# A change to a kernel

A Trainium2 kernel in raw Bass. Each change is traced through the code before it is run; then its result is given, and at the end why.

## The inputs

From the reference program:

~~~python
kernel_name = 'mk_audio_tower_d1_tok_audfeat2048_r4_5f5965'
~~~

The reference program's inputs, by name, type and shape:

~~~text
x: float32 [64, 250, 64]
L0_tok_W: float32 [1024, 512]
L0_tok_b: float32 [512]
L0_tok_g1: float32 [1024]
L0_tok_b1: float32 [1024]
L0_tok_g2: float32 [512]
L0_tok_b2: float32 [512]
L0_attn_Wq: float32 [512, 512]
L0_attn_Wk: float32 [512, 512]
L0_attn_Wv: float32 [512, 512]
L0_attn_Wo: float32 [512, 512]
L0_attn_gamma: float32 [32]
L0_attn_beta: float32 [32]
L0_ffn_gate_w: float32 [64, 512]
L0_ffn_w_gate: float32 [64, 512, 352]
L0_ffn_w_up: float32 [64, 512, 352]
L0_ffn_w_down: float32 [64, 352, 512]
L0_ffn_sw_gate: float32 [512, 704]
L0_ffn_sw_up: float32 [512, 704]
L0_ffn_sw_down: float32 [704, 512]
~~~

## The kernel

This version passes the check below. Parts that the changes do not touch are left out, as marked.

~~~python
from contextlib import ExitStack
import concourse.bass as bass
from concourse import mybir
ALU = mybir.AluOpType
ACT = mybir.ActivationFunctionType
AX = mybir.AxisListType
F32 = mybir.dt.float32
F16 = mybir.dt.float16
U32 = mybir.dt.uint32
P = 128
SEQ = 15
TILE = 8 * SEQ
EPS_TOK, EPS = 1e-6, 1e-5
TOP = 6
CAP = 64
BANK = 512
def build(nc, x, w_tok, b_tok, g1, b1, g2, b2, wq_t, wk_t, wv_t, wo_t, gamma, beta, gate_t,
          w_gate, w_up, w_down, sw_gate, sw_up, sw_down, out):
    TOK, IN = x.shape
    HID = w_tok.shape[1]
    TILES = TOK // TILE
    KI, KH = IN // P, HID // P
    D = gamma.shape[0]
    HEADS = HID // D
    E, _, I = w_gate.shape
    IC = [(c * P, min(P, I - c * P)) for c in range(-(-I // P))]
    SI = sw_gate.shape[1]
    ROW = HID + E
    ALL = TOK + CAP
    EPAIRS = E // 2
    ROUND = 4
    ROUNDS = EPAIRS // ROUND
    SPAN = 32
    SH = SI // 2
    HC = [(c * P, min(P, SH - c * P)) for c in range(-(-SH // P))]
    assert ROUNDS == TILES and SH <= BANK
    table = nc.dram_tensor("table", [ALL, ROW], F32).ap()
    ctx = ExitStack()
    with ctx:
        def sb(name, shape, dt=F32):
            return ctx.enter_context(nc.sbuf_tensor(name, shape, dt))
        start = {}
        def sem(name, first=0):
            s = ctx.enter_context(nc.semaphore(name))
            start[name] = first
            return s
        def done(eng, s, n, each=1):
            eng.wait_ge(s, (n + 1) * each + start[s.name])
        def reusable(eng, s, n, depth):
            assert start[s.name] >= depth
            eng.wait_ge(s, n + 1 + start[s.name] - depth)
        def held(eng, s, value, carrier):
            eng.wait_ge(s, value)
            eng.sem_inc(carrier, 1)
        bank = [ctx.enter_context(nc.psum_tensor(f"bank{i}", [P, BANK], F32)) for i in range(8)]
        h_mem = sb("H", [P, TILES * HID])
        H = h_mem[0:TILE, :].rearrange("p (t n) -> p t n", t=TILES)
        X2T = sb("X2T", [P, KH, TOK])
        logits = sb("logits", [TILE, TILES, E])
        ident = sb("ident", [P, P])
        FULL = I // P
        GU = 2 * KH * I
        WD = 2 * len(IC) * HID
        def slot_of(gate, up, down, rest):
            return ([g.rearrange("p (c i) -> p c i", c=KH) for g in gate],
                    [u.rearrange("p (c i) -> p c i", c=KH) for u in up],
                    [d.rearrange("p (c n) -> p c n", c=FULL) for d in down],
                    rest.rearrange("p (e n) -> p e n", e=2))
        def ring_slot(t):
            d, gu = FULL * HID, KH * I
            return slot_of([t[:, WD + h * gu:WD + (h + 1) * gu] for h in range(2)],
                           [t[:, WD + GU + h * gu:WD + GU + (h + 1) * gu] for h in range(2)],
                           [t[:, h * d:(h + 1) * d] for h in range(2)], t[:, 2 * d:WD])
        RING = 2 * GU + WD
        ring0 = sb("ring0", [P, RING])
        WORDS = KI * HID + 4 * KH * HID
        wmem = sb("wmem", [P, WORDS])
        wt = wmem[:, 0:KI * HID].rearrange("p (c n) -> p c n", c=KI)
        def attn_w(i):
            a = KI * HID + i * KH * HID
            return wmem[:, a:a + KH * HID].rearrange("p (c n) -> p c n", c=KH)
        wq, wk, wv, wo = (attn_w(i) for i in range(4))
        assert KH * SI <= KI * HID and KH * SI + 2 * len(HC) * HID <= 3 * KH * HID
        swg = wmem[:, 0:KH * SI].rearrange("p (c n) -> p c n", c=KH)
        swu = wmem[:, KI * HID:KI * HID + KH * SI].rearrange("p (c n) -> p c n", c=KH)
# ... lines 86 to 89 left out
        WORK = 21300
        work = sb("work", [P, WORK])
        ring1 = work[:, WORK - RING:WORK]
        def carve(part, words):
            a = work_words[part]
            work_words[part] += words
            assert work_words[part] <= WORK - (2 * GU if part == 0 else RING), (part, work_words)
            return work[:, a:a + words]
        oh = carve(0, CAP * E // 2).bitcast(F16).rearrange("p (h s a) -> p h s a", h=2, s=CAP)
        slot_no = carve(0, CAP * EPAIRS // 2).bitcast(F16).rearrange("p (s a) -> p s a", s=CAP)
        listed = carve(0, 2 * BANK)
        b2r = carve(0, HID)
        g2r = carve(0, HID)
        b_row = carve(0, HID)
        oT = carve(0, KH * TILE).rearrange("p (c q) -> p c q", c=KH)
        x2_now = oT
        x2 = carve(0, HID).rearrange("p (c q) -> p c q", c=KH)
        vv = carve(0, HID)
        att = carve(0, KH * 4 * TILE).rearrange("p (g n) -> p g n", g=KH)
        xT = att[:, 0:2, :].rearrange("p g (c q) -> p (g c) q", c=4)
        DENSE_EARLY = work_words[0]
        aT = carve(0, KH * TILE).rearrange("p (c q) -> p c q", c=KH)
        kT = aT
        qB = carve(0, KH * 4 * TILE).rearrange("p (g j q) -> p g j q", g=KH, j=4)
        xin = carve(0, IN).rearrange("p (c q) -> p c q", c=KI)
        a_n = carve(0, HID).rearrange("p (c q) -> p c q", c=KH)
        qk = carve(0, 2 * HID)
        sq = carve(0, 2 * HID)
        zi = sq[:, 0:KH * TILE]
        zeros = ring1[:, RING - 2 * HID:RING]
        xg = [carve(2, ROW) for _ in range(ROUND)]
        xgT = [carve(2, KH * P).rearrange("p (c q) -> p c q", c=KH) for _ in range(2)]
        act = [carve(2, I) for _ in range(2)]
        hT = [carve(2, len(IC) * P).rearrange("p (c q) -> p c q", c=len(IC)) for _ in range(2)]
        ys = [carve(2, HID) for _ in range(ROUND)]
        work_words[2] = max(work_words[2], DENSE_EARLY)
        s_x = carve(2, KH * TILE).rearrange("p (c q) -> p c q", c=KH)
        s_a = carve(2, SI).rearrange("p (a n) -> p a n", a=2)
        s_hT = carve(2, 2 * len(HC) * TILE).rearrange("p (c q) -> p c q", q=TILE)
        s_y = carve(2, HID)
        gu, d = KH * I, FULL * HID
        wo_at = KI * HID + 3 * KH * HID
        sw_end = KH * SI
        assert GU + d <= TILES * HID and gu <= KH * HID and sw_end + 2 * HID <= KI * HID
        assert ROW * ROUND + KH * P * 2 + 2 * I + 2 * len(IC) * P + HID * ROUND + gu <= DENSE_EARLY
        assert work_words[2] + d <= WORK - RING
# ... lines 136 to 157 left out
        FAR = 1024.0
        CHOICE_FLOOR = -87.3
# ... lines 160 to 167 left out
        before = sb("before", [TILE, E], F16)
# ... lines 169 to 190 left out
        carry_v = sem("carry_v")
        consts = sem("consts")
        consts_v = sem("consts_v")
        x_st = sem("x_st"); x_mv = sem("x_mv"); x_sd = sem("x_sd"); x_rs = sem("x_rs")
# ... lines 195 to 211 left out
        qk_ok = sem("qk_ok")
        qk_tp = sem("qk_tp", 2)
        k_ev = sem("k_ev", 2)
        q_ev = sem("q_ev", 2)
        s_mm = sem("s_mm", 4)
        s_sq = sem("s_sq", 4)
        s_ok = sem("s_ok")
        pv_mm = sem("pv_mm", 1)
        z_add = sem("z_add"); z_inv = sem("z_inv")
# ... lines 221 to 242 left out
        PIECES = 7
# ... lines 244 to 271 left out
        def tile_rows(a, t, c):
            return a[bass.ds(t * TILE, TILE), :].rearrange("t (c q) -> t c q", c=c)
        gamma_row = gamma.rearrange("(a d) -> a d", a=1)
        beta_row = beta.rearrange("(a d) -> a d", a=1)
        def piece(sp, i, k, pair):
            gate, up, down, rest = wslot[i]
            if k < 4:
                w, src, h = ((gate, w_gate), (up, w_up))[k // 2] + (k % 2,)
                to, of = w[h], src[bass.ds(2 * pair + h, 1)].rearrange("e (p c) i -> p (e c) i", p=P)
            elif k < 6:
                to = down[k - 4]
                of = w_down[bass.ds(2 * pair + k - 4, 1), 0:FULL * P, :].rearrange("e (c p) n -> p (e c) n", p=P)
            else:
                to = rest[0:I - FULL * P]
                of = w_down[bass.ds(2 * pair, 2), FULL * P:I, :].rearrange("e p n -> p e n")
            sp.dma_start(to, of).then_inc(w_in[i][k], 16)
        def load_pair(sp, i, pair):
            for k in range(PIECES):
                piece(sp, i, k, pair)
        AHEAD = 3
        def slot_no_of(pair):
            if pair < 3:
                return pair, 0
            return (pair - 1) % 2, (pair - 1) // 2 if pair % 2 else (pair - 2) // 2
        def load_again(sp, slot, pieces, pair, turn_no, freed_by=None):
            for k in pieces:
                if k in (0, 2, 4):
                    done(sp, (g_mm, None, u_mm, None, y_mm)[k], pair - 2 if freed_by is None else freed_by)
                if k < AHEAD:
                    sp.wait_ge(w_in[slot][PIECES - AHEAD + k], 16 * turn_no)
                elif isinstance(pair, int) and pair == EPAIRS - 1 and k >= 4:
                    sp.wait_ge(w_in[1 - slot][k], 16 * turn_no)
                else:
                    j, n = (slot, turn_no) if k < 4 else (1 - slot, turn_no + slot)
                    sp.wait_ge(w_in[j][k - AHEAD], 16 * n + 16)
                piece(sp, slot, k, pair)
        def heads(v):
            return v[0:TILE, :].rearrange("p (h d) -> p h d", d=D)
        def bcast_head(r):
            return r[:, :].unsqueeze(1).to_broadcast([TILE, HEADS, D])
        def per_head(s):
            return s.unsqueeze(2).to_broadcast([TILE, 2 * HEADS, D])
        RT_MASK, RT_PLACE, RT_ONE_HOT, RT_STEPS = 8, 9, 11, 12
        RT_CHOICE = 3
        LISTED = 5
        ZEROED = 16 * (2 + ALL // (2 * P))
        block = ctx.enter_context(nc.Block())
        @block.sync
        def _(sp):
# ... lines 321 to 333 left out
            sp.dma_start(xin[0:TILE], tile_rows(x, 1, KI)).then_inc(x_in, 16)
            for w, s in ((wq, wq_t), (wk, wk_t), (wv, wv_t)):
                sp.dma_start(w, s.rearrange("(p c) n -> p c n", p=P)).then_inc(w_qkv_in, 16)
            sp.dma_start(wo, wo_t.rearrange("(c p) n -> p c n", p=P)).then_inc(w_o_in, 16)
            sp.dma_start(gt[:, :, :], gate_t.rearrange("(p c) n -> p c n", p=P)).then_inc(w_o_in, 16)
            load_pair(sp, 0, 0)
            def dense_turn(t, more):
                if more:
                    done(sp, x_tp, t + 1)
                    sp.dma_start(xin[0:TILE], tile_rows(x, t + 2, KI)).then_inc(x_in, 16)
                done(sp, r_add, t)
                sp.dma_start(out[bass.ds(t * TILE, TILE), :].rearrange("t (a n) -> t a n", a=1),
                             H[:, bass.ds(t, 1), :]).then_inc(h_out, 16)
                done(sp, x2_ok, t)
                sp.dma_start(table[bass.ds(t * TILE, TILE), 0:HID].rearrange("t (c q) -> t c q", c=KH),
                             x2[0:TILE]).then_inc(x2_out, 16)
            dense_turn(0, True)
            sp.wait_ge(zero_out, ZEROED)
            for k in range(4):
                piece(sp, 1, k, 1)
            with sp.Fori(1, TILES - 2) as t:
                dense_turn(t, True)
            done(sp, h_mm, TILES - 1)
            sp.dma_start(swg, sw_gate.rearrange("(p c) n -> p c n", p=P)).then_inc(sw_in, 16)
# ... lines 358 to 391 left out
            sp.wait_ge(merged, 16)
        @block.gpsimd
        def _(pool):
            def pool_done(s, n):
                held(pool, s, n + 1 + start[s.name], carry_p)
            for s in (added_all, s_added):
                pool.sem_inc(s, start[s.name])
            nc.gpsimd.memset(ident[:, :], 0.0)
            nc.gpsimd.memset(seen[:, :], 1.0)
            nc.gpsimd.memset(upper[:, :], 1.0).then_inc(consts, 1)
            pool.wait_ge(consts, 1)
            nc.gpsimd.affine_select(out=ident[:, :], in_=ident[:, :], compare_op=ALU.not_equal, fill=1.0,
                                    base=0, pattern=[[-1, P]], channel_multiplier=1).then_inc(consts, 1)
            nc.gpsimd.affine_select(out=upper[:, :], in_=upper[:, :], compare_op=ALU.is_gt, fill=0.0,
                                    base=0, pattern=[[1, TILE]], channel_multiplier=-1).then_inc(consts, 1)
            v = seen[:, :].rearrange("k (b i) -> k b i", i=SEQ)
            for n, (pat, base, cm) in enumerate((([[-SEQ, TILE // SEQ], [0, SEQ]], 0, 1),
                                                 ([[SEQ, TILE // SEQ], [0, SEQ]], SEQ - 1, -1),
                                                 ([[SEQ, TILE // SEQ], [1, SEQ]], 0, -1))):
                nc.gpsimd.affine_select(out=v, in_=v, compare_op=ALU.is_ge, fill=0.0, base=base,
                                        pattern=pat, channel_multiplier=cm).then_inc(consts, 1)
                pool.wait_ge(consts, 4 + n)
            nc.gpsimd.iota(expert_no[:, :], pattern=[[1, E]], base=0, channel_multiplier=0,
                           allow_small_or_imprecise_dtypes=True)
            nc.gpsimd.iota(token_no[:, :], pattern=[[0, SPAN]], base=1, channel_multiplier=1,
                           allow_small_or_imprecise_dtypes=True)
            nc.gpsimd.iota(empty_row[:, :], pattern=[[0, 1]], base=TOK + 1, channel_multiplier=1,
                           allow_small_or_imprecise_dtypes=True)
            nc.gpsimd.iota(slot_no[0:TILE], pattern=[[1, CAP], [0, EPAIRS]], base=-int(FAR), channel_multiplier=0,
                           allow_small_or_imprecise_dtypes=True)
            nc.gpsimd.memset(before[:, :], 0.0)
            nc.gpsimd.memset(listed, 0.0)
            nc.gpsimd.memset(qB, 0.0).then_inc(consts, 1)
            pool.wait_ge(rows_in, 80)
            def add_beta(t):
                for b in range(2):
                    pool_done(qk_g, 2 * t + b)
                    half = qk[0:TILE, b * HID:(b + 1) * HID].rearrange("p (h d) -> p h d", d=D)
                    nc.gpsimd.tensor_tensor(half, half, bcast_head(bet), ALU.add).then_inc(qk_b, 1)
            def mask_scores(t):
                for g in range(KH):
                    pool_done(s_sq, t * KH + g)
                    v4 = att[0:TILE, g, :].rearrange("p (j q) -> p j q", j=4)
                    nc.gpsimd.tensor_tensor(v4, v4, seen[:, :].unsqueeze(1).to_broadcast([TILE, 4, TILE]),
                                            ALU.mult).then_inc(s_ok, 1)
            pool.wait_ge(w_o_in, 32)
            nc.gpsimd.memset(zeros, 0.0).then_inc(mem_zero, 1)
            pool.wait_ge(mem_zero, 1)
            pool.dma_start(table[TOK:ALL, :], zeros[0:CAP, 0:ROW]).then_inc(zero_out, 16)
            pool.dma_start(out[TOK:ALL, :], zeros[0:CAP, 0:HID]).then_inc(zero_out, 16)
            for a in range(ALL, 2 * ALL, 2 * P):
                pool.dma_start(out[a:a + 2 * P, :].rearrange("(p r) n -> p (r n)", p=P), zeros).then_inc(zero_out, 16)
            add_beta(0)
            with pool.Fori(0, TILES - 1) as t:
                mask_scores(t)
                add_beta(t + 1)
            mask_scores(TILES - 1)
            def gather(q, pair):
                pool_done(list_cp, pair)
                nc.gpsimd.indirect_dma_start(
                    out=xg[q], out_offset=None, in_=table,
                    in_offset=bass.IndirectOffsetOnAxis(ap=list_in[:, q:q + 1], axis=0),
                    bounds_check=ALL - 1, oob_is_err=True).then_inc(xg_in[q], 16)
            def gather_again(q, pair):
                pool_done(xg_tp, pair - ROUND)
                pool_done(w_cp, pair - ROUND)
                gather(q, pair)
            def add_shared(t, pairs):
                pool_done(sy_ev, t)
                pool.dma_start(out[bass.ds(t * TILE, TILE), :], s_y[0:TILE, :], accum_op=ALU.add).then_inc(added, 16)
                held(pool, added, 16 * (pairs + t) + 16, carry_p)
                pool.sem_inc(s_added, 1)
            def expert_turn(q, pair, r, more):
                first = isinstance(pair, int) and r == 0
                shared = q == ROUND - 1 and not first
                if shared:
                    add_shared(r, pair)
                tiles = 1 if first else r + shared
                pool_done(y_ev, pair)
                pool_done(list_out_cp, pair)
                nc.gpsimd.indirect_dma_start(
                    out=out, out_offset=bass.IndirectOffsetOnAxis(ap=list_out[:, q:q + 1], axis=0),
                    in_=ys[q], in_offset=None, bounds_check=2 * ALL - 1, oob_is_err=True,
                    compute_op=ALU.add).then_inc(added, 16)
                if more:
# ... lines 477 to 487 left out
            for q in range(ROUND):
                expert_turn(q, q, 0, True)
            with pool.Fori(1, ROUNDS - 2) as r:
                for q in range(ROUND):
                    expert_turn(q, ROUND * r + q, r, True)
            for pair in range(EPAIRS - 2 * ROUND, EPAIRS):
                expert_turn(pair % ROUND, pair, pair // ROUND, pair + ROUND + 1 < EPAIRS)
# ... lines 495 to 499 left out
        def _(act_):
            for s in (k_ev, s_sq, lg_ev, x2T_ev, silu, xg_ev, y_ev, shT_ev, sy_ev):
                act_.sem_inc(s, start[s.name])
            def by_chunk(b, n=KH):
                return b[:, 0:n * TILE].rearrange("p (c q) -> p c q", c=n)
            def root(k, before, after, t, e):
                done(act_, before, t)
                nc.scalar.activation(sd[:, k:k + 1], mv[:, k, 1:2], ACT.Sqrt, bias=e[0:TILE, 0:1])\
                    .then_inc(after, 1)
            def patches_turned(t):
                done(act_, x_tp, t)
                reusable(act_, h_mm, t, 1)
                for c in range(KI):
                    ins = nc.scalar.activation(xT[:, c, :], by_chunk(bank[4 + c // 4])[:, c % 4, :], ACT.Identity,
                                               bias=b1c[:, c:c + 1], scale=g1c[:, c:c + 1])
                ins.then_inc(x_ev, 1)
            def a_turned(t):
                done(act_, a_tp, t)
                reusable(act_, qkv_mm, 3 * t + 2, 3)
                nc.scalar.copy(aT, by_chunk(bank[3])).then_inc(a_ev, 1)
            def v_taken(t):
                done(act_, qkv_mm, 3 * t + 2)
                if not isinstance(t, int) or t:
                    done(act_, pv_mm, t - 1)
                nc.scalar.copy(vv[0:TILE, :], bank[6][0:TILE, :]).then_inc(v_ev, 1)
            def qk_squared(t):
                done(act_, qk_c, t)
                reusable(act_, qk_v, t, 1)
                nc.scalar.activation(sq[0:TILE, :], qk[0:TILE, :], ACT.Square).then_inc(qk_sq, 1)
            def qk_root(t):
                done(act_, qk_v, t)
                nc.scalar.activation(hsd[:, :], hvar[:, :], ACT.Sqrt, bias=eps[0:TILE, 0:1], scale=1.0 / D)\
                    .then_inc(qk_sd, 1)
            def k_turned(t):
                done(act_, qk_tp, 2 * t)
                reusable(act_, s_mm, 4 * t + 3, 4)
                for b in range(2, 4):
                    nc.scalar.copy(qB[D * b:D * b + D, :, b, :], by_chunk(bank[0])[D * b:D * b + D])
                done(act_, qk_tp, 2 * t + 1)
                nc.scalar.copy(kT, by_chunk(bank[1])).then_inc(k_ev, 1)
            def scores_squared(t, groups):
                for g in groups:
                    done(act_, s_mm, t * KH + g)
                    nc.scalar.activation(att[0:TILE, g, :], bank[4 + g % 3][0:TILE, 0:4 * TILE],
                                         ACT.Square, scale=float(D) ** -0.5).then_inc(s_sq, 1)
            def x2_turned(t):
                done(act_, x2_tp, t)
                reusable(act_, lg_mm, t, 1)
                nc.scalar.copy(x2_now, by_chunk(bank[3])).then_inc(x2_ev, 1)
            def x2_kept(t):
                nc.scalar.copy(X2T[:, :, bass.ds(t * TILE, TILE)], by_chunk(bank[3])).then_inc(x2T_ev, 1)
            def logits_taken(t):
                done(act_, lg_mm, t)
                nc.scalar.copy(logits_now[:, :], bank[3][0:TILE, 0:E]).then_inc(lg_ev, 1)
            def dense_turn(t, first=False, last=False, more=True):
                k_turned(t)
                if not first:
                    x2_turned(t - 1)
                    x2_kept(t - 1)
                scores_squared(t, (0,))
                if not last:
                    root(1, h_mv, h_sd, t + 1, eps_tok)
                scores_squared(t, (1, 2, 3))
                if not first:
                    logits_taken(t - 1)
                if not last:
                    root(2, a_mv, a_sd, t + 1, eps)
                    a_turned(t + 1)
                if more:
                    root(0, x_mv, x_sd, t + 2, eps_tok)
                if not last:
                    v_taken(t + 1)
                if more:
                    patches_turned(t + 2)
                if not last:
                    qk_squared(t + 1)
                    qk_root(t + 1)
# ... lines 577 to 589 left out
            qk_root(0)
            dense_turn(0, first=True)
            with act_.Fori(1, TILES - 2) as t:
                dense_turn(t)
            dense_turn(TILES - 2, more=False)
            dense_turn(TILES - 1, last=True, more=False)
            x2_turned(TILES - 1)
            x2_kept(TILES - 1)
# ... lines 598 to 600 left out
            def turned(q, pair):
                done(act_, xg_tp, pair)
                reusable(act_, u_mm, pair, 2)
                nc.scalar.copy(xgT[q % 2], bank[2][:, :].rearrange("p (c q) -> p c q", c=KH)).then_inc(xg_ev, 1)
            def gated(q, pair):
                done(act_, g_mm, pair)
                reusable(act_, h_tp, pair, 2)
                nc.scalar.activation(act[q % 2], bank[0][:, 0:I], ACT.Silu).then_inc(silu, 1)
            def result(q, pair):
                done(act_, y_mm, pair)
                reusable(act_, added_all, pair, ROUND)
                nc.scalar.copy(ys[q], bank[4][:, :]).then_inc(y_ev, 1)
            def s_gated(t, h):
                done(act_, sgu_mm, 2 * t + h)
                reusable(act_, sh_tp, 2 * t + h, 2)
                nc.scalar.activation(s_a[0:TILE, h, :], bank[5][0:TILE, 0:SH], ACT.Silu).then_inc(s_silu, 1)
            def s_turned(t, h):
                done(act_, sh_tp, 2 * t + h)
                reusable(act_, sy_mm, t, 1)
                full = SH // P
                c = h * len(HC)
                nc.scalar.copy(s_hT[:, c:c + full, :],
                               bank[7][:, 0:full * TILE].rearrange("p (c q) -> p c q", q=TILE))
                nc.scalar.copy(s_hT[0:SH - full * P, c + full, :],
                               bank[7][0:SH - full * P, full * TILE:(full + 1) * TILE]).then_inc(shT_ev, 1)
            def s_result(t):
                done(act_, sy_mm, t)
                reusable(act_, s_added, t, 1)
                nc.scalar.copy(s_y[0:TILE, :], bank[5][0:TILE, :]).then_inc(sy_ev, 1)
            def expert_turn(q, p, r):
                if not isinstance(p, int) or p + 1 < EPAIRS:
                    gated(q + 1, p + 1)
                first = isinstance(p, int) and r == 0
                if q == ROUND - 1 and not first:
                    s_result(r)
                if not isinstance(p, int) or p + 2 < EPAIRS:
# ... lines 637 to 663 left out
        def _(v):
            for s in (h_add, qk_v, q_ev, o_ok, list_add, h_ok, hT_ev):
                v.sem_inc(s, start[s.name])
            nc.vector.memset(eps_tok[:, :], EPS_TOK)
# ... lines 668 to 670 left out
            def patch_stats(t):
                held(v, x_in, 16 * t + 16, carry_v)
                for b in range(2):
                    ins = nc.vector.bn_stats(st_x[:, b, :], xin[0:TILE, b * KI // 2:(b + 1) * KI // 2, :]
                                             .rearrange("p c q -> p (c q)"))
                ins.then_inc(x_st, 1)
                held(v, x_st, t + 1, carry_v)
                nc.vector.bn_aggr(mv[:, 0, :], st_x[:, :, :].rearrange("p a b -> p (a b)")).then_inc(x_mv, 1)
            def norm_stats(k, t, s_in, s_st, s_mv):
                held(v, s_in, t + 1 + start[s_in.name], carry_v)
                nc.vector.bn_stats(st_h[:, k - 1, :], H[:, bass.ds(t, 1), :].rearrange("p a n -> p (a n)"))\
                    .then_inc(s_st, 1)
                held(v, s_st, t + 1, carry_v)
                nc.vector.bn_aggr(mv[:, k, :], st_h[:, k - 1, :]).then_inc(s_mv, 1)
            def inverse(k, t, s_sd, s_rs):
                done(v, s_sd, t)
                nc.vector.reciprocal(rs[:, k:k + 1], sd[:, k:k + 1]).then_inc(s_rs, 1)
                done(v, s_rs, t)
            def normed(k, to, of):
                return nc.vector.tensor_scalar(to, of, mv[:, k, 0:1], rs[:, k:k + 1], ALU.subtract, ALU.mult)
            def patch_norm(t):
                inverse(0, t, x_sd, x_rs)
                normed(0, xin[0:TILE], xin[0:TILE]).then_inc(x_n, 1)
            def chunks(view):
                return view.rearrange("p a (q c) -> p (a c) q", c=KH)
            def token_row(t):
                done(v, h_mm, t)
                row = H[:, bass.ds(t, 1), :]
                nc.vector.tensor_tensor(row, bank[2][0:TILE, :].unsqueeze(1), b_row[0:TILE, :].unsqueeze(1),
                                        ALU.add).then_inc(h_add, 1)
            def token_norm(t):
                row = H[:, bass.ds(t, 1), :]
                norm_stats(1, t, h_add, h_st, h_mv)
                done(v, h_mv, t)
                nc.vector.scalar_tensor_tensor(row, row, mv[:, 1, 0:1], g2r[0:TILE, :].unsqueeze(1),
                                               ALU.subtract, ALU.mult).then_inc(h_g, 1)
                inverse(1, t, h_sd, h_rs)
                done(v, h_g, t)
                nc.vector.scalar_tensor_tensor(row, row, rs[:, 1:2], b2r[0:TILE, :].unsqueeze(1),
                                               ALU.mult, ALU.add).then_inc(h_b, 1)
                norm_stats(2, t, h_b, a_st, a_mv)
                inverse(2, t, a_sd, a_rs)
                reusable(v, a_tp, t, 1)
                normed(2, a_n[0:TILE], chunks(row)).then_inc(a_ok, 1)
            def q_turned(t):
                done(v, qk_tp, 2 * t)
                reusable(v, s_mm, 4 * t + 3, 4)
                for b in range(2):
                    ins = nc.vector.tensor_copy(qB[D * b:D * b + D, :, b, :],
                                                bank[0][D * b:D * b + D, 0:4 * TILE].rearrange("p (g q) -> p g q", g=KH))
                ins.then_inc(q_ev, 1)
            def divided(t):
                done(v, pv_mm, t)
                reusable(v, o_ok, t, 1)
                nc.vector.tensor_scalar(zi, bank[2][:, 0:4 * TILE], EPS, None, ALU.add).then_inc(z_add, 1)
                done(v, z_add, t)
                nc.vector.reciprocal(zi, zi).then_inc(z_inv, 1)
                done(v, z_inv, t)
                reusable(v, o_mm, t, 1)
                nc.vector.tensor_tensor(oT.rearrange("p c q -> p (c q)"), bank[7][:, 0:4 * TILE], zi, ALU.mult)\
                    .then_inc(o_ok, 1)
            def by_gamma(t, b):
                done(v, qkv_mm, 3 * t + b)
                reusable(v, qk_tp, 2 * t + b, 2)
                nc.vector.tensor_tensor(
                    qk[0:TILE, b * HID:(b + 1) * HID].rearrange("p (h d) -> p h d", d=D),
                    bank[4 + b][0:TILE, :].rearrange("p (h d) -> p h d", d=D),
                    gam[:, :].unsqueeze(1).to_broadcast([TILE, HEADS, D]), ALU.mult).then_inc(qk_g, 1)
            def qk_centred(t):
                done(v, qk_b, 2 * t + 1)
                nc.vector.tensor_reduce(hsum[:, :], heads(qk), AX.X, ALU.add).then_inc(qk_s, 1)
                done(v, qk_s, t)
                nc.vector.tensor_scalar(hsum[:, :], hsum[:, :], 1.0 / D, None, ALU.mult).then_inc(qk_m, 1)
                done(v, qk_m, t)
                nc.vector.tensor_tensor(heads(qk), heads(qk), per_head(hsum[:, :]), ALU.subtract).then_inc(qk_c, 1)
            def qk_variance(t):
                done(v, qk_sq, t)
                nc.vector.tensor_reduce(hvar[:, :], heads(sq), AX.X, ALU.add).then_inc(qk_v, 1)
            def qk_scaled(t):
                done(v, qk_sd, t)
                nc.vector.reciprocal(hsd[:, :], hsd[:, :]).then_inc(qk_r, 1)
                done(v, qk_r, t)
                nc.vector.tensor_tensor(heads(qk), heads(qk), per_head(hsd[:, :]), ALU.mult).then_inc(qk_ok, 1)
            def residual(t):
                done(v, o_mm, t)
                row = H[:, bass.ds(t, 1), :]
                nc.vector.tensor_tensor(row, bank[3][0:TILE, :].unsqueeze(1), row, ALU.add).then_inc(r_add, 1)
                norm_stats(3, t, r_add, r_st, r_mv)
            def x2_norm(t):
                inverse(3, t, r_sd, r_rs)
                reusable(v, x2_tp, t, 1)
                if not isinstance(t, int) or t:
                    v.wait_ge(x2_out, 16 * t)
                normed(3, x2[0:TILE], chunks(H[:, bass.ds(t, 1), :])).then_inc(x2_ok, 1)
            def routed(t, n):
                return RT_STEPS * t + n
# ... lines 767 to 799 left out
            def route_list(t):
                done(v, idx_mm, t)
                for b in range(2):
                    part = listed[:, b * BANK:(b + 1) * BANK]
                    ins = nc.vector.tensor_tensor(part, part, bank[b][:, :], ALU.add)
                ins.then_inc(list_add, 1)
                nc.vector.tensor_scalar(token_no[:, :], token_no[:, :], float(TILE), None, ALU.add).then_inc(rt, 1)
            def columns(t):
                done(v, s_mm, TILES * KH - 1)
                nc.vector.tensor_copy(s_x, X2T[:, :, bass.ds(t * TILE, TILE)]).then_inc(sx_cp, 1)
            def s_gated(t, h):
                done(v, s_silu, 2 * t + h)
                nc.vector.tensor_tensor(s_a[0:TILE, h, :], s_a[0:TILE, h, :], bank[6][0:TILE, 0:SH], ALU.mult)\
                    .then_inc(sh_ok, 1)
            def dense_turn(t, first=False, last=False, more=True):
                q_turned(t)
                if not last:
                    token_row(t + 1)
                    token_norm(t + 1)
                if not first:
                    route_mask(t - 1)
                if last:
                    columns(0)
                divided(t)
                if more:
                    patch_stats(t + 2)
                if not last:
                    by_gamma(t + 1, 0)
                if more:
# ... lines 829 to 842 left out
            patch_stats(0)
            v.wait_ge(consts, 2)
            for h in range(2):
                nc.vector.memset(out_half[CAP * h:CAP * h + CAP, :], float(h * ALL - 1))
# ... lines 847 to 857 left out
            qk_scaled(0)
            v.wait_ge(consts, 7)
            nc.vector.tensor_scalar(empty_row[CAP:P, :], empty_row[CAP:P, :], float(-CAP), None, ALU.add)
            dense_turn(0, first=True)
# ... lines 862 to 892 left out
            def take_list(q, pair):
                nc.vector.tensor_copy(list_in[:, q:q + 1], row_in[:, bass.ds(pair, 1)]).then_inc(list_cp, 1)
# ... lines 895 to 909 left out
            def turned(q, pair):
                i = q % 2
                done(v, h_tp, pair)
                reusable(v, y_mm, pair, 2)
                full = I // P
                nc.vector.tensor_copy(hT[i][:, 0:full, :], bank[3][:, 0:full * P].rearrange("p (c q) -> p c q", c=full))
                nc.vector.tensor_copy(hT[i][0:I - full * P, full, :], bank[3][0:I - full * P, full * P:(full + 1) * P])\
                    .then_inc(hT_ev, 1)
                reusable(v, added_all, pair, ROUND)
                nc.vector.tensor_copy(list_out[:, q:q + 1], row_out[:, bass.ds(pair, 1)]).then_inc(list_out_cp, 1)
            def expert_turn(q, p, r):
                looped = not isinstance(p, int)
                turned(q, p)
                if looped or p + 1 < EPAIRS:
                    gated((q + 1) % ROUND, p + 1, r + (q + 1) // ROUND, looped or p + 1 + ROUND < EPAIRS)
                if q < 2 and (looped or r > 0):
                    s_gated(r, q)
                if q == 1 and (looped or 0 < r < TILES - 1):
                    columns(r + 1)
            for q in range(ROUND):
                take_list(q, q)
            s_gated(0, 1)
            columns(1)
            gated(0, 0, 0, True)
            for q in range(ROUND):
                expert_turn(q, q, 0)
# ... lines 936 to 941 left out
        def _(pe):
            for s in (h_mm, a_tp, qkv_mm, qk_tp, s_mm, pv_mm, o_mm, x2_tp, lg_mm, idx_mm, xg_tp,
                      g_mm, u_mm, h_tp, y_mm, sh_tp, sy_mm):
                pe.sem_inc(s, start[s.name])
            id_t = ident[0:TILE, 0:TILE]
            def turned(b, of, n=KH):
                for c in range(n):
                    ins = pe.transpose(b[:, c * TILE:(c + 1) * TILE], of[0:TILE, c, :], id_t)
                return ins
            def product(b, of, w, n=KH, cols=HID):
                for c in range(n):
                    ins = pe.matmul(b[0:TILE, 0:cols], of[:, c, :], w[:, c, :], start=(c == 0), stop=(c == n - 1))
                return ins
            def patches(t):
                done(pe, x_n, t)
                for b in range(2):
                    if not isinstance(t, int) or t >= 2:
                        done(pe, qk_g, 2 * (t - 1) + b)
                    ins = turned(bank[4 + b], xin[:, 4 * b:4 * b + 4])
                ins.then_inc(x_tp, 1)
            def tokens(t, chunks=(0, KI)):
                if chunks[0] == 0:
                    done(pe, x_ev, t)
                    reusable(pe, h_add, t, 1)
                    if not isinstance(t, int) or t >= 2:
                        done(pe, o_ok, t - 2)
                for c in range(*chunks):
                    ins = pe.matmul(bank[2][0:TILE, :], xT[:, c, :], wt[:, c, :], start=(c == 0), stop=(c == KI - 1),
                                    skip_group_check=True)
                if chunks[1] == KI:
                    ins.then_inc(h_mm, 1)
            def a_columns(t):
                done(pe, a_ok, t)
                reusable(pe, lg_ev, t, 2)
                turned(bank[3], a_n).then_inc(a_tp, 1)
            def routed(t, n):
                return RT_STEPS * t + n
            def queue_places(t):
                pe.wait_ge(rt, routed(t, RT_MASK))
                if not isinstance(t, int) or t + 1 < TILES:
                    done(pe, o_ok, t + 1)
                pe.matmul(bank[7][0:TILE, 0:E], upper[:, :], mask[:, :], start=True, stop=False)
                pe.matmul(bank[7][0:TILE, 0:E], ones_b[:, :], before[:, :], start=False, stop=True)\
                    .then_inc(place_mm, 1)
            def slot_lists(t):
                pe.wait_ge(rt, routed(t, RT_ONE_HOT))
                for b in range(2):
                    for g in range(P // SPAN):
                        first = SPAN * (g % 2) + SPAN // 2 * b
                        ins = pe.matmul(bank[b][SPAN * g:SPAN * g + SPAN, :], token_no[:, :],
                                        oh[0:TILE, g // 2, first:first + SPAN // 2, :].rearrange("p s a -> p (s a)"),
                                        start=True, stop=True, skip_group_check=True, tile_position=(0, SPAN * g))
                ins.then_inc(idx_mm, 1)
            def qkv(t, route=None):
                done(pe, a_ev, t)
                reusable(pe, s_sq, t * KH + 3, 4)
                for b, w in enumerate((wq, wk, wv)):
                    product(bank[4 + b], aT, w).then_inc(qkv_mm, 1)
                    if b == 1 and route is not None:
                        queue_places(route)
            def qk_columns(t):
                done(pe, qk_ok, t)
                if not isinstance(t, int) or t >= 2:
                    done(pe, list_add, t - 2)
                turned(bank[0], qk[:, 0:HID].rearrange("p (c q) -> p c q", c=KH)).then_inc(qk_tp, 1)
                turned(bank[1], qk[:, HID:2 * HID].rearrange("p (c q) -> p c q", c=KH)).then_inc(qk_tp, 1)
            def scores(t):
                done(pe, q_ev, t)
                done(pe, k_ev, t)
                done(pe, v_ev, t)
                for g in range(KH):
                    if g == 3:
                        done(pe, s_sq, t * KH)
                    pe.matmul(bank[4 + g % 3][0:TILE, 0:4 * TILE], kT[:, g, :],
                              qB[:, g, :, :].rearrange("p j q -> p (j q)"), start=True, stop=True)\
                        .then_inc(s_mm, 1)
            def heads_sums(t, last):
                reusable(pe, o_ok, t, 1)
                if not last:
                    done(pe, h_add, t + 1)
                for g in range(KH):
                    if g == KH - 1 and not last:
                        a_columns(t + 1)
                    done(pe, s_ok, t * KH + g)
                    cols = slice(g * TILE, (g + 1) * TILE)
                    for b in range(4):
                        h = 4 * g + b
                        rhs = att[0:TILE, g, b * TILE:(b + 1) * TILE]
                        pe.matmul(bank[7][D * b:D * b + D, cols], vv[0:TILE, h * D:(h + 1) * D], rhs,
                                  start=(g == 0), stop=True, skip_group_check=True, tile_position=(0, D * b))
                        ins = pe.matmul(bank[2][D * b:D * b + D, cols], ones[:, :], rhs,
                                        start=(g == 0), stop=True, skip_group_check=True,
                                        tile_position=(0, D * b))
                ins.then_inc(pv_mm, 1)
            def attention_out(t, last):
                done(pe, o_ok, t)
                if last:
                    done(pe, lg_ev, t - 1)
                product(bank[3], oT, wo).then_inc(o_mm, 1)
            def x2_columns(t):
                done(pe, x2_ok, t)
                turned(bank[3], x2).then_inc(x2_tp, 1)
            def gate_logits(t):
                done(pe, x2_ev, t)
                done(pe, x2T_ev, t)
                product(bank[3], x2_now, gt, cols=E).then_inc(lg_mm, 1)
            def s_gate_up(t, h):
                if h == 0:
                    done(pe, sx_cp, t)
                    reusable(pe, sy_ev, t, 1)
                else:
                    done(pe, sh_ok, 2 * t)
                for b, w in ((5, swg), (6, swu)):
                    for c in range(KH):
                        ins = pe.matmul(bank[b][0:TILE, 0:SH], s_x[:, c, :], w[:, c, h * SH:(h + 1) * SH],
                                        start=(c == 0), stop=(c == KH - 1))
                ins.then_inc(sgu_mm, 1)
            def s_inner(t, h):
                done(pe, sh_ok, 2 * t + h)
                reusable(pe, shT_ev, 2 * t + h, 1)
                for c, (a, w) in enumerate(HC):
                    ins = pe.transpose(bank[7][0:w, c * TILE:(c + 1) * TILE], s_a[0:TILE, h, a:a + w], id_t)
                ins.then_inc(sh_tp, 1)
            def s_down(t, h):
                done(pe, shT_ev, 2 * t + h)
                for c, (a, w) in enumerate(HC):
                    k = h * len(HC) + c
                    ins = pe.matmul(bank[5][0:TILE, :], s_hT[0:w, k, :], swd[0:w, k, :],
                                    start=(k == 0), stop=(k == 2 * len(HC) - 1))
                if h:
                    ins.then_inc(sy_mm, 1)
            def dense_turn(t, first=False, last=False, more=True):
                if not first and not last:
                    tokens(t + 1, (0, KI - 1))
                qk_columns(t)
                if not first and not last:
                    tokens(t + 1, (KI - 1, KI))
                if not first:
                    x2_columns(t - 1)
                scores(t)
                if not first:
                    gate_logits(t - 1)
                heads_sums(t, last)
                if not last:
                    qkv(t + 1, None if first else t - 1)
                    if more:
                        patches(t + 2)
                    attention_out(t, last)
                    if not first:
                        slot_lists(t - 1)
                else:
                    done(pe, s_sq, TILES * KH - 1)
                    pe.wait_ge(sw_in, 96)
                    s_gate_up(0, 0)
                    attention_out(t, last)
                    queue_places(t - 1)
                    slot_lists(t - 1)
            pe.wait_ge(consts, 2)
            patches(0)
            pe.wait_ge(w_tok_in[0], 16)
# ... lines 1102 to 1111 left out
            tokens(1, (KI // 2, KI))
            dense_turn(0, first=True)
            with pe.Fori(1, TILES - 2) as t:
                dense_turn(t)
            dense_turn(TILES - 2, more=False)
            dense_turn(TILES - 1, last=True)
            x2_columns(TILES - 1)
            gate_logits(TILES - 1)
            queue_places(TILES - 1)
            slot_lists(TILES - 1)
            def rows(q, pair, r):
                pe.wait_ge(xg_in[q], 16 * r + 16)
                reusable(pe, xg_ev, pair, 1)
                for c in range(KH):
                    ins = pe.transpose(bank[2][:, c * P:(c + 1) * P], xg[q][:, c * P:(c + 1) * P], ident[:, :])
                ins.then_inc(xg_tp, 1)
# ... lines 1128 to 1140 left out
            def inner(q, pair):
                done(pe, h_ok, pair)
                reusable(pe, hT_ev, pair, 1)
                for c, (a, w) in enumerate(IC):
                    ins = pe.transpose(bank[3][0:w, c * P:(c + 1) * P], act[q % 2][:, a:a + w], ident[:, :])
                ins.then_inc(h_tp, 1)
            def down(q, pair, slot, turn_no):
# ... lines 1148 to 1152 left out
                reusable(pe, y_ev, pair, 1)
                for c, (a, w) in enumerate(IC):
                    for h in range(2):
                        of = whole[h][:, c, :] if c < FULL else rest[0:w, h, :]
# ... lines 1157 to 1159 left out
            def expert_turn(q, p, r):
# ... lines 1161 to 1163 left out
                elif p + 1 < EPAIRS:
                    gate_up(q + 1, p + 1, *slot_no_of(p + 1))
                if q == ROUND - 1 and (looped or r > 0):
                    s_down(r, 1)
                inner(q, p)
                if looped or p + 2 < EPAIRS:
                    rows((q + 2) % ROUND, p + 2, r + (q + 2) // ROUND)
                if q < ROUND - 1 and (looped or r > 0):
                    if q == 0:
                        s_gate_up(r, 0)
# ... lines 1174 to 1185 left out
            pe.wait_ge(ls, LISTED)
            rows(0, 0, 0)
            s_inner(0, 1)
            gate_up(0, 0, 0, 0)
            rows(1, 1, 0)
            s_down(0, 0)
            s_down(0, 1)
            for q in range(ROUND):
                expert_turn(q, q, 0)
            with pe.Fori(1, ROUNDS - 1) as r:
                for q in range(ROUND):
                    expert_turn(q, ROUND * r + q, r)
            for q in range(ROUND):
                expert_turn(q, EPAIRS - ROUND + q, ROUNDS - 1)
_INS = ['x', 'w_tok', 'b_tok', 'g1', 'b1', 'g2', 'b2', 'wq_t', 'wk_t', 'wv_t', 'wo_t', 'gamma', 'beta', 'gate_t',
        'w_gate', 'w_up', 'w_down', 'sw_gate', 'sw_up', 'sw_down']
def layout(inputs):
    import numpy as np
    a = {k: np.asarray(v) for k, v in inputs.items()}
    x = a['x']
    n_in = a['L0_tok_W'].shape[0]
    per = n_in // x.shape[2]
    n = x.shape[1] // per
    rows = x[:, :n * per, :].reshape(x.shape[0] * n, n_in)
    g = {
        'x': rows, 'w_tok': a['L0_tok_W'], 'b_tok': a['L0_tok_b'].reshape(1, -1),
        'g1': a['L0_tok_g1'].reshape(-1, P).T, 'b1': a['L0_tok_b1'].reshape(-1, P).T,
        'g2': a['L0_tok_g2'].reshape(1, -1), 'b2': a['L0_tok_b2'].reshape(1, -1),
        'wq_t': a['L0_attn_Wq'].T, 'wk_t': a['L0_attn_Wk'].T, 'wv_t': a['L0_attn_Wv'].T, 'wo_t': a['L0_attn_Wo'].T,
        'gamma': a['L0_attn_gamma'], 'beta': a['L0_attn_beta'], 'gate_t': a['L0_ffn_gate_w'].T,
    }
    for name in ('w_gate', 'w_up', 'w_down', 'sw_gate', 'sw_up', 'sw_down'):
        g[name] = a['L0_ffn_' + name]
    return {k: np.ascontiguousarray(v) for k, v in g.items()}, (x.shape[0], n)
def kernel(**inputs):
    import concourse.bacc as _bacc
    from concourse import mybir as _mybir
    from concourse.bass_utils import run_bass_kernel_spmd as _run
    arrays, (batch, n) = layout(inputs)
    nc = _bacc.Bacc("TRN2", target_bir_lowering=False, num_devices=1)
    args = [nc.dram_tensor(f"in_{k}", arrays[k].shape, _mybir.dt.from_np(arrays[k].dtype), kind="ExternalInput").ap()
            for k in _INS]
    hid = arrays['w_tok'].shape[1]
    out = nc.dram_tensor("out_0", (2 * (batch * n + CAP), hid), _mybir.dt.float32, kind="ExternalOutput").ap()
    build(nc, *args, out)
    r = _run(nc, [{f"in_{k}": arrays[k] for k in _INS}], core_ids=[0])
    return r.results[0]["out_0"][:batch * n].reshape(batch, n, hid)
~~~

## The check

Each version is built for the chip and then run in the instruction-level simulator with its race detector on. The run must end, and the outputs must be finite and agree with the reference within bounds. A version can fail by a data race, a semaphore race, a deadlock, NaN or inf, wrong values, a read of memory that it has not written, or a refusal by the build. The simulator fills memory that was never written with NaN and refuses most reads of bytes that still belong to an earlier tile.

## Change 1, to the kernel above

~~~diff
--- before.py
+++ after.py
@@ -53,6 +53,8 @@
             eng.wait_ge(s, value)
             eng.sem_inc(carrier, 1)
         bank = [ctx.enter_context(nc.psum_tensor(f"bank{i}", [P, BANK], F32)) for i in range(8)]
+        score_bank = [bank[4], bank[5], bank[6], bank[1]]
+        SCORED = (3, 0, 1, 2)
         h_mem = sb("H", [P, TILES * HID])
         H = h_mem[0:TILE, :].rearrange("p (t n) -> p t n", t=TILES)
         X2T = sb("X2T", [P, KH, TOK])
@@ -110,7 +112,7 @@
         DENSE_EARLY = work_words[0]
         aT = carve(0, KH * TILE).rearrange("p (c q) -> p c q", c=KH)
         kT = aT
-        qB = carve(0, KH * 4 * TILE).rearrange("p (g j q) -> p g j q", g=KH, j=4)
+        qT = carve(0, KH * TILE).rearrange("p (c q) -> p c q", c=KH)
         xin = carve(0, IN).rearrange("p (c q) -> p c q", c=KI)
         a_n = carve(0, HID).rearrange("p (c q) -> p c q", c=KH)
         qk = carve(0, 2 * HID)
@@ -420,8 +422,7 @@
             nc.gpsimd.iota(slot_no[0:TILE], pattern=[[1, CAP], [0, EPAIRS]], base=-int(FAR), channel_multiplier=0,
                            allow_small_or_imprecise_dtypes=True)
             nc.gpsimd.memset(before[:, :], 0.0)
-            nc.gpsimd.memset(listed, 0.0)
-            nc.gpsimd.memset(qB, 0.0).then_inc(consts, 1)
+            nc.gpsimd.memset(listed, 0.0).then_inc(consts, 1)
             pool.wait_ge(rows_in, 80)
             def add_beta(t):
                 for b in range(2):
@@ -431,7 +432,7 @@
             def mask_scores(t):
                 for g in range(KH):
                     pool_done(s_sq, t * KH + g)
-                    v4 = att[0:TILE, g, :].rearrange("p (j q) -> p j q", j=4)
+                    v4 = att[0:TILE, SCORED[g], :].rearrange("p (j q) -> p j q", j=4)
                     nc.gpsimd.tensor_tensor(v4, v4, seen[:, :].unsqueeze(1).to_broadcast([TILE, 4, TILE]),
                                             ALU.mult).then_inc(s_ok, 1)
             pool.wait_ge(w_o_in, 32)
@@ -531,16 +532,13 @@
                 nc.scalar.activation(hsd[:, :], hvar[:, :], ACT.Sqrt, bias=eps[0:TILE, 0:1], scale=1.0 / D)\
                     .then_inc(qk_sd, 1)
             def k_turned(t):
-                done(act_, qk_tp, 2 * t)
+                done(act_, qk_tp, 2 * t + 1)
                 reusable(act_, s_mm, 4 * t + 3, 4)
-                for b in range(2, 4):
-                    nc.scalar.copy(qB[D * b:D * b + D, :, b, :], by_chunk(bank[0])[D * b:D * b + D])
-                done(act_, qk_tp, 2 * t + 1)
                 nc.scalar.copy(kT, by_chunk(bank[1])).then_inc(k_ev, 1)
             def scores_squared(t, groups):
                 for g in groups:
                     done(act_, s_mm, t * KH + g)
-                    nc.scalar.activation(att[0:TILE, g, :], bank[4 + g % 3][0:TILE, 0:4 * TILE],
+                    nc.scalar.activation(att[0:TILE, SCORED[g], :], score_bank[SCORED[g]][0:TILE, 0:4 * TILE],
                                          ACT.Square, scale=float(D) ** -0.5).then_inc(s_sq, 1)
             def x2_turned(t):
                 done(act_, x2_tp, t)
@@ -715,10 +713,7 @@
             def q_turned(t):
                 done(v, qk_tp, 2 * t)
                 reusable(v, s_mm, 4 * t + 3, 4)
-                for b in range(2):
-                    ins = nc.vector.tensor_copy(qB[D * b:D * b + D, :, b, :],
-                                                bank[0][D * b:D * b + D, 0:4 * TILE].rearrange("p (g q) -> p g q", g=KH))
-                ins.then_inc(q_ev, 1)
+                nc.vector.tensor_copy(qT, bank[0][:, 0:4 * TILE].rearrange("p (g q) -> p g q", g=KH)).then_inc(q_ev, 1)
             def divided(t):
                 done(v, pv_mm, t)
                 reusable(v, o_ok, t, 1)
@@ -1010,27 +1005,30 @@
                 done(pe, k_ev, t)
                 done(pe, v_ev, t)
                 for g in range(KH):
-                    if g == 3:
-                        done(pe, s_sq, t * KH)
-                    pe.matmul(bank[4 + g % 3][0:TILE, 0:4 * TILE], kT[:, g, :],
-                              qB[:, g, :, :].rearrange("p j q -> p (j q)"), start=True, stop=True)\
-                        .then_inc(s_mm, 1)
+                    for j in range(4):
+                        rows = slice(D * j, D * j + D)
+                        ins = pe.matmul(score_bank[(g + j) % 4][0:TILE, j * TILE:(j + 1) * TILE], kT[rows, g, :],
+                                        qT[rows, g, :], start=True, stop=True, skip_group_check=True,
+                                        tile_position=(D * j, 0))
+                        if g == KH - 1:
+                            ins.then_inc(s_mm, 1)
             def heads_sums(t, last):
                 reusable(pe, o_ok, t, 1)
                 if not last:
                     done(pe, h_add, t + 1)
-                for g in range(KH):
-                    if g == KH - 1 and not last:
+                for n, k in enumerate(SCORED):
+                    if n == KH - 1 and not last:
                         a_columns(t + 1)
-                    done(pe, s_ok, t * KH + g)
-                    cols = slice(g * TILE, (g + 1) * TILE)
+                    done(pe, s_ok, t * KH + n)
                     for b in range(4):
+                        g = (k - b) % 4
+                        cols = slice(g * TILE, (g + 1) * TILE)
                         h = 4 * g + b
-                        rhs = att[0:TILE, g, b * TILE:(b + 1) * TILE]
+                        rhs = att[0:TILE, k, b * TILE:(b + 1) * TILE]
                         pe.matmul(bank[7][D * b:D * b + D, cols], vv[0:TILE, h * D:(h + 1) * D], rhs,
-                                  start=(g == 0), stop=True, skip_group_check=True, tile_position=(0, D * b))
+                                  start=(n == 0), stop=True, skip_group_check=True, tile_position=(0, D * b))
                         ins = pe.matmul(bank[2][D * b:D * b + D, cols], ones[:, :], rhs,
-                                        start=(g == 0), stop=True, skip_group_check=True,
+                                        start=(n == 0), stop=True, skip_group_check=True,
                                         tile_position=(0, D * b))
                 ins.then_inc(pv_mm, 1)
             def attention_out(t, last):
~~~

### Trace

**1. Hunks in order.**
- `score_bank` = banks 4, 5, 6, 1, and `SCORED = (3, 0, 1, 2)`.
- `qB` (1920 words) becomes `qT` (480 words), so `xin`, `a_n`, `qk` and `sq` move down 1440 words in `work`.
- The Pool memset of `qB` goes, and its `consts` increment moves to `listed`.
- `mask_scores` indexes `att` by `SCORED[g]`.
- `k_turned` drops its copies from bank 0 and its wait on `qk_tp` 2t.
- `scores_squared` uses `SCORED` and `score_bank`.
- `q_turned` becomes one copy of bank 0 into `qT`.
- `scores` issues 16 row-tiled matmuls and drops the `s_sq` wait.
- `heads_sums` iterates over `SCORED` with `g = (k - b) % 4`.

**2. Does `consts` still reach 7?** The upper memset gives 1, two selects give 3, three more give 6, and the `listed` memset gives 7. The awaited value 7 is reached. Each `qT` word is written by `q_turned` before `done(pe, q_ev, t)` passes, so no zero fill is needed.

**3. Are the score operands right?** For j=2, `rows` is 64:96. `kT[rows, g, :]` and `qT[rows, g, :]` are both [32, 120], and the tile position is (64, 0). The Trainium skill's TensorE page puts row tiles at 0/32/64/96, matching the operand starts. The output spans partitions 0:120, columns 240:360, inside one bank. Head 4g+j occupies chunk g, partitions 32j to 32j+31, in both operands. The local name `rows` hides the later function `rows` only inside `scores`, which does not call it.

**4. Does each `s_mm` increment mean a complete bank?** Bank slots by (g, j):
- g=0 writes slots 0,1,2,3
- g=1 writes 1,2,3,0
- g=2 writes 2,3,0,1
- g=3 writes 3,0,1,2

Slot 3 gets (0,3), (1,2), (2,1), (3,0), and the last of these carries increment 0. Slots 0, 1 and 2 finish at increments 1, 2 and 3. This is exactly `SCORED`. Matmuls complete in program order, so increment n covers all four parts of slot `SCORED[n]`. Each part has its own 120 columns. `start=True` clears bits, not data, and nothing accumulates, so values survive.

**5. Is the head mapping kept in `heads_sums`?** Slot k, column block b holds group (k−b)%4. For k=3, b=1, g is 2, h is 9, and the output columns are 240:360 at partitions 32:64. Across k=3,0,1,2 with b=1, g takes 2,3,0,1, so each is covered once. `start=(n == 0)` clears each quadrant once in banks 7 and 2. Later n write other columns with clear bits and overwrite. The values match the old layout.

**6. Bank 1, the new score target.** `k_turned` reads it and raises `k_ev`, and `scores` waits `done(pe, k_ev, t)`. An earlier user is `slot_lists(t-2)`, read by `route_list`. `qk_columns(t)` waits `done(pe, list_add, t - 2)` before that. The next writer in turn t is `slot_lists(t-1)`, after `heads_sums(t)`, which waits `s_ok` 4t to 4t+3. Each `s_ok` follows its `s_sq`, so the ScalarE read of bank 1 has ended. In turn 0 no list exists, and `qk_columns(1)` is also after `heads_sums(0)`. The last turn waits `done(pe, s_sq, TILES * KH - 1)` first. Ordered throughout.

**7. Banks 4, 5, 6.** `v_ev` guards bank 6. `qk_ok` follows the `by_gamma` reads of 4 and 5. Patches for t+1 lie in banks 4 and 5 until `patches_turned`, and `tokens(t + 1)` waits `x_ev` before `scores(t)`. Afterwards `qkv(t+1)` waits a raw `s_sq` of 4(t+1)+4, all four squares of turn t over the start of 4. The removed `done(pe, s_sq, t * KH)` guarded bank 4's second use, which no longer exists.

**8. Row tiles sharing a bank.** Matmul (0,1) writes bank 5 from row tile 32, and three instructions later (1,0) writes bank 5 from row tile 0. No wait stands between them. The PSUM page says different row tiles must not access one bank at once and that software must separate them. Is there overlap? Tile 0's second matmul follows its first on the same rows. By the TensorE page's model, tile 1's first began about 4 ns after tile 0's, and its tail may touch. Destination columns are disjoint (120:240 against 0:120), and starts and ends are in program order. No byte is contested, but a chip collision is possible. Whether the detector treats two in-order TensorE writes as a conflict is not shown. This stays open as the main risk.

**9. Shared SBUF: `att`, `kT`, `qT`.** `xT` covers `att` slots 0 and 1. Tokens finish reading before `scores(t)` on the same in-order engine, and squares wait `s_mm`. `patches_turned(t+2)` waits `x_tp`, issued after `heads_sums(t)`. `a_turned(t+1)` overwrites `kT` only after `scores_squared` has awaited the final `s_mm`. `q_turned(t+1)` waits, through `reusable(v, s_mm, 4 * t + 3, 4)`, for all score matmuls of the previous turn. Pool masks slot `SCORED[g]` after the matching `s_sq`. Bank 0 is now read by `q_turned` alone, and later writers follow `q_ev`.

**10. Shifted layout.** From `DENSE_EARLY`: `aT` 0–480, `qT` 480–960, `xin` 960–1984, `a_n` 1984–2496, `qk` 2496–3520, `sq` 3520–4544. `s_x` lies on `aT` and waits for all `s_mm`. The assert `sw_end + 2 * HID <= KI * HID` bounds SI by 768. So `s_a`, `s_hT` (at most 720) and `s_y` end by 2480, over `qT`, `xin` and `a_n`. `s_a` is written after `sgu_mm`, and the first such matmul is after the last `scores`. By then `xin`, `a_n` and `qT` have been read for the last time. No clash.

**11. The expert slot in `work`.** The assert `work_words[2] + d <= WORK - RING` hints at a down weight beyond `s_y`, now over `a_n`, `qk` or perhaps `sq`. Its placement and its waits are in left-out lines, so nothing is concluded.

**12. Removed ScalarE wait.** `qk_tp` 2t+1 implies 2t, both incremented in order by one engine. `k_ev` still rises once per turn, and nothing circular appears.

**13. Weighing.** Data mapping, counts and buffer reuse all close. The riskiest new access is the score write to bank 1, closed by `done(pe, k_ev, t)` before it and the `s_ok` waits after it. Two doubts remain: the row-tile sharing of step 8, which would show as a bank conflict, and the unseen slot timing of step 11. Neither gives a certain failure, so the forecast is a narrow pass.

Verdict before the run: it passes the check (chance of passing: 60 in 100).

### Result

The version failed with a data race.

~~~text
PsumBankConflict: PSUM bank conflict (core 0): PE WRITE(bank5) and the earlier PE WRITE(bank5) both use PSUM bank 5, partitions 0-31, and nothing orders them: the earlier instruction is PE instruction #58 and engine PE is only synchronized with PE instructions through #56. PSUM collision: two Tensor Engine matmuls from different row tiles (stationary operands at SBUF partitions 32 and 0, tiling mode 32x128) write the same PSUM bank quadrant (partitions 0-119 and 0-119) without ordering. The PE array runs different row tiles of one tiling mode concurrently; on trn2 this is NRT error 1004 (PSUM_COLLISION) at 4 or more fp32 columns per matmul and silently wrong sums at 1-2 columns.
Prior Instruction I-2278 :  PE Matmult out=[dt.float32@bank5_set+120:[[512, 120], [1, 120]]] in=[dt.float32@work_set+691136:[[21300, 32], [1, 120]], dt.float32@work_set+690656:[[21300, 32], [1, 120]]] start_tensor_calc=True stop_tensor_calc=True tile_size=(32, 128) tile_position=(32, 0) 
Current Instruction I-2281 :  PE Matmult out=[dt.float32@bank5_set:[[512, 120], [1, 120]]] in=[dt.float32@work_set+9656:[[21300, 32], [1, 120]], dt.float32@work_set+9176:[[21300, 32], [1, 120]]] start_tensor_calc=True stop_tensor_calc=True tile_size=(32, 128) tile_position=(0, 0) 
~~~

## Trying a fix

Step 8 found this fault: bank 5 holds (0,1), the prior write I-2278 from row tile 32 at +120, and (1,0), the current write I-2281 from row tile 0. PE synchronized only through #56 leaves instruction #58 unordered. Each row tile needs its own bank, so `(g + j) % 4` must become `j`.

~~~diff
--- before.py
+++ after.py
@@ -55,5 +55,5 @@
         bank = [ctx.enter_context(nc.psum_tensor(f"bank{i}", [P, BANK], F32)) for i in range(8)]
         score_bank = [bank[4], bank[5], bank[6], bank[1]]
-        SCORED = (3, 0, 1, 2)
+        SCORED = (0, 1, 2, 3)
         h_mem = sb("H", [P, TILES * HID])
         H = h_mem[0:TILE, :].rearrange("p (t n) -> p t n", t=TILES)
@@ -1008,5 +1008,5 @@
                     for j in range(4):
                         rows = slice(D * j, D * j + D)
-                        ins = pe.matmul(score_bank[(g + j) % 4][0:TILE, j * TILE:(j + 1) * TILE], kT[rows, g, :],
+                        ins = pe.matmul(score_bank[j][0:TILE, g * TILE:(g + 1) * TILE], kT[rows, g, :],
                                         qT[rows, g, :], start=True, stop=True, skip_group_check=True,
                                         tile_position=(D * j, 0))
@@ -1022,7 +1022,6 @@
                     done(pe, s_ok, t * KH + n)
                     for b in range(4):
-                        g = (k - b) % 4
-                        cols = slice(g * TILE, (g + 1) * TILE)
-                        h = 4 * g + b
+                        cols = slice(k * TILE, (k + 1) * TILE)
+                        h = 4 * b + k
                         rhs = att[0:TILE, k, b * TILE:(b + 1) * TILE]
                         pe.matmul(bank[7][D * b:D * b + D, cols], vv[0:TILE, h * D:(h + 1) * D], rhs,
@@ -1210,5 +1209,7 @@
         'g1': a['L0_tok_g1'].reshape(-1, P).T, 'b1': a['L0_tok_b1'].reshape(-1, P).T,
         'g2': a['L0_tok_g2'].reshape(1, -1), 'b2': a['L0_tok_b2'].reshape(1, -1),
-        'wq_t': a['L0_attn_Wq'].T, 'wk_t': a['L0_attn_Wk'].T, 'wv_t': a['L0_attn_Wv'].T, 'wo_t': a['L0_attn_Wo'].T,
+        'wq_t': a['L0_attn_Wq'].T, 'wk_t': a['L0_attn_Wk'].T, 'wv_t': a['L0_attn_Wv'].T,
+        'wo_t': a['L0_attn_Wo'].T.reshape(4, 4, -1, a['L0_attn_Wo'].shape[0]).transpose(1, 0, 2, 3)
+        .reshape(a['L0_attn_Wo'].T.shape),
         'gamma': a['L0_attn_gamma'], 'beta': a['L0_attn_beta'], 'gate_t': a['L0_ffn_gate_w'].T,
     }
~~~

Each score bank now has one row tile, and its g=3 matmul completes it in slot order 0 to 3. Head 4b+k goes to column chunk k, quadrant b, so `heads_sums` keeps its four column tiles, and the rows of `wo_t` are permuted to match. Counts and space are unchanged. The new risk is a wrong permutation. The unseen expert-slot waits over the shifted `work` buffers may hide a second fault, so a pass is likely but not certain. Chance of passing: 77 in 100.

The patched version passed the check.

The pass confirms that one bank per row tile, with `heads_sums` and the `wo_t` rows following, removes the conflict and keeps the values; the patched version was not run on a chip. It cures the fault. The "needs its own bank" and the "must become `j`" are false: a completion wait between the rounds of g would also order the writes. The rotated slot layout is given up, and `layout` now fixes 4 by 4 heads. No hunk was tested alone.

## Why change 1 failed

The rule comes from the message and from the Trainium skill's PSUM page: different row tiles of one tiling mode run concurrently, so two of them may not write one bank and quadrant unordered. Before the change each score matmul took all of `kT[:, g, :]`, so `scores` had no separate row tiles.

On a chip such writes, when they overlap, can end in status 1004 at this width. The kernel itself was not run on a chip.

The trace in hindsight. Step 8 found the exact pair and the rule, but kept them only as an open risk. It wrote "No byte is contested, but a chip collision is possible" and "Whether the detector treats two in-order TensorE writes as a conflict is not shown". Disjoint columns do not help, because the PSUM page guards by bank and quadrant. Program order does not help either: the page names two TensorE writes from different row tiles as a measured collision and leaves their ordering to software. The loop has no wait among its 16 matmuls, and `[0:TILE]` gives every one of them the same quadrants.

Step 13 then said "Neither gives a certain failure" and ranked the bank 1 write as riskiest. The missing ordering was certain from the code, and that outweighs whether the tails happen to overlap. The recounts of increments and heads in steps 4 and 5 hold. Step 9's "Bank 0 is now read by `q_turned` alone" holds only for the query columns: `route_list` reads `bank[b]` too, which `qk_columns` orders through `list_add`, so the fault does not lie there. Step 11 named no fault, and the patched version passed with that placement unchanged.

To carry over. When matmuls run in row tiles, list for each PSUM bank and quadrant the row tiles that write it. Writes from two different ones of one tiling mode that neither a completion wait nor an explicit drain orders are a conflict, even on disjoint columns and in program order.
